# A change to a kernel

A Trainium2 kernel in raw Bass. Each change is traced through the code before it is run; then its result is given, and at the end why.

## The inputs

From the reference program:

~~~python
kernel_name = 'mk_flamingo_gated_d4_seqx_r8_36b1dd'
~~~

The reference program's inputs, by name, type and shape:

~~~text
x: float32 [32, 64, 256]
ctx_1024: float32 [32, 64, 128]
fside_BxSx2_0: float32 [32, 64, 2]
mask_BxS2_bf1: bool [32, 64]
g_xattn: float32 [4]
g_ffn: float32 [4]
L0_xattn_Wq: float32 [256, 256]
L0_xattn_bq: float32 [256]
L0_xattn_Wk: float32 [128, 256]
L0_xattn_bk: float32 [256]
L0_xattn_Wv: float32 [128, 256]
L0_xattn_bv: float32 [256]
L0_xattn_Wkv_dca: float32 [128, 512]
L0_xattn_bkv_dca: float32 [512]
L0_xattn_qn_w: float32 [16]
L0_xattn_qn_b: float32 [16]
L0_xattn_kn_w: float32 [16]
L0_xattn_kn_b: float32 [16]
L0_xattn_kn_dca_w: float32 [16]
L0_xattn_kn_dca_b: float32 [16]
L0_xattn_Wo: float32 [256, 256]
L0_xattn_bo: float32 [256]
L0_ffn_w_gate: float32 [256, 8]
L0_ffn_wi_0: float32 [8, 256, 128]
L0_ffn_wi_1: float32 [8, 256, 128]
L0_ffn_wo: float32 [8, 128, 256]
L1_xattn_Wq: float32 [256, 2048]
L1_xattn_Wk: float32 [128, 2048]
L1_xattn_Wv: float32 [128, 2048]
L1_xattn_Wo: float32 [2048, 256]
L1_xattn_gq: float32 [128]
L1_xattn_gk: float32 [128]
L1_ffn_Wr: float32 [256, 8]
L1_ffn_Wg: float32 [8, 256, 176]
L1_ffn_Wu: float32 [8, 256, 176]
L1_ffn_Wd: float32 [8, 176, 256]
L2_xattn_Wq: float32 [256, 256]
L2_xattn_Wkv: float32 [128, 512]
L2_xattn_Wout: float32 [256, 256]
L2_xattn_bout: float32 [256]
L2_ffn_Wr: float32 [256, 8]
L2_ffn_Wg: float32 [8, 256, 256]
L2_ffn_Wu: float32 [8, 256, 256]
L2_ffn_Wd: float32 [8, 256, 256]
L3_xattn_Wq: float32 [256, 2048]
L3_xattn_Wk: float32 [128, 1024]
L3_xattn_Wv: float32 [128, 1024]
L3_xattn_Wo: float32 [2048, 256]
L3_ffn_router_w: float32 [8, 256]
L3_ffn_down_w: float32 [8, 16, 256]
L3_ffn_up_w: float32 [8, 256, 16]
~~~

## The kernel

This version passes the check below. Parts that the changes do not touch are left out, as marked.

~~~python
from contextlib import ExitStack
import concourse.bass as bass
from concourse import mybir
F32 = mybir.dt.float32
U32 = mybir.dt.uint32
I32 = mybir.dt.int32
U8 = mybir.dt.uint8
ALU = mybir.AluOpType
ACT = mybir.ActivationFunctionType
AX = mybir.AxisListType.X
P = 128
PI = 3.141592653589793
BATCH, SEQ, DIM, CTX = 32, 64, 256, 128
TILES = BATCH * SEQ // P
KC = DIM // P
GROUP = 512 // P
GROUPS = TILES // GROUP
EXPERTS = 8
LN_EPS = 1e-5
CHUNK_HEADS = 8
def sem(signal):
    return signal[0]
def per(signal):
    return signal[1]
def at(signal, tile, n):
    return tile * signal[1] + (signal[2] + n)
def over_tiles(eng, body, tail=1, n=TILES):
    body(0)
    with eng.Fori(1, n - tail) as i:
        body(i)
    for i in range(n - tail, n):
        body(i)
def first(i):
    return isinstance(i, int) and i == 0
def within(i, n):
    return isinstance(i, int) and i >= TILES - n
def is_last(i):
    return isinstance(i, int) and i == TILES - 1
def flamingo_kernel(nc, io, out, parts):
    ctx = ExitStack()
    with ctx:
        signals, in_use = {}, []
        def sb(name, shape, dt=F32):
            return ctx.enter_context(nc.sbuf_tensor(name, shape, dt))
        def ps(name):
            return ctx.enter_context(nc.psum_tensor(name, [P, 512], F32))
        def counted(name, n):
# ... lines 48 to 52 left out
        def block_ends(n=TILES):
            for one in in_use:
                one[2] += n * one[1]
            del in_use[:]
# ... lines 57 to 59 left out
        ident = sb("ident", [P, P])
# ... lines 61 to 63 left out
        half_g = sb("half_g", [P, 4])
        quarter_g = sb("quarter_g", [P, 4])
        minus_half = sb("minus_half", [P, 32])
        ln_eps = sb("ln_eps", [P, 1])
        rms_eps = sb("rms_eps", [P, 4])
        head_eps = sb("head_eps", [P, 32])
        iota8 = sb("iota8", [P, EXPERTS])
        small = {
            "st": sb("st", [P, 6]), "mv": sb("mv", [P, 2]), "rstd": sb("rstd", [P, 1]),
            "var": sb("var", [P, 1]),
        }
        xn = sb("xn", [P, DIM])
        xcT = sb("xcT", [P, 3, P])
# ... lines 77 to 79 left out
        bank_t = [ps("bank_t0"), ps("bank_t1")]
        bank_p = [ps("bank_p0"), ps("bank_p1")]
        bank_s = [ps("bank_s0"), ps("bank_s1")]
        bank_o = ps("bank_o")
        bank_y = ps("bank_y")
# ... lines 85 to 117 left out
        def wait_apart(eng, sem, value):
            eng.wait_ge(sem, value)
            eng.sem_inc(stood_apart, 1)
        def ln_signals():
            S = counted
            return dict(stats=S("ln_stats", 1), var=S("ln_var", 1), aggr=S("ln_aggr", 1), rstd=S("ln_rstd", 1), xn=S("xn_ready", 1),
                        turned=S("x_turned", 1), xT=S("xT_ready", 1))
        def ln_stats(dve, s, i):
            if not first(i):
                dve.wait_ge(sem(s["xn"]), at(s["xn"], i, 0))
            dve.bn_stats(small["st"][:, :], x[:, i, :]).then_inc(sem(s["stats"]), 1)
            wait_apart(dve, sem(s["stats"]), at(s["stats"], i, 1))
            dve.bn_aggr(small["mv"][:, :], small["st"][:, :]).then_inc(sem(s["aggr"]), 1)
        def ln_apply(dve, s, i):
            dve.wait_ge(sem(s["rstd"]), at(s["rstd"], i, 1))
            if not first(i):
                dve.wait_ge(sem(s["turned"]), at(s["turned"], i, 0))
            dve.tensor_scalar(xn[:, :], x[:, i, :], small["mv"][:, 0:1], small["rstd"][:, 0:1],
                              ALU.subtract, ALU.mult).then_inc(sem(s["xn"]), 1)
        def dve_layernorm(dve, s, i):
            ln_stats(dve, s, i)
            ln_apply(dve, s, i)
        def pool_rstd(pool, s, i):
            pool.wait_ge(sem(s["aggr"]), at(s["aggr"], i, 1))
            if not first(i):
                pool.wait_ge(sem(s["xn"]), at(s["xn"], i, 0))
            pool.tensor_tensor(small["var"][:, :], small["mv"][:, 1:2], ln_eps[:, :], ALU.add)\
                .then_inc(sem(s["var"]), 1)
            pool.wait_ge(sem(s["var"]), at(s["var"], i, 1))
            pool.tensor_tensor(small["rstd"][:, :], small["var"][:, :], minus_half[:, 0:1], ALU.pow)\
                .then_inc(sem(s["rstd"]), 1)
        def pe_turn_x(pe, s, i, bank, c_in=None, bank_free=None):
            pe.wait_ge(sem(s["xn"]), at(s["xn"], i, 1))
            if bank_free is not None:
                bank_free()
            for k in range(KC):
                mm = pe.transpose(bank[:, k * P:(k + 1) * P], xn[:, k * P:(k + 1) * P], ident[:, :])
            if c_in is not None:
                c_in()
                mm = pe.transpose(bank[:, 2 * P:3 * P], c_tok[:, :], ident[:, :])
            mm.then_inc(sem(s["turned"]), 1)
        with nc.Block() as block:
# ... lines 160 to 168 left out
            def _(pool):
                pool.memset(ident[:, :], 0.0).then_inc(setup, 1)
# ... lines 171 to 173 left out
                pool.memset(minus_half[:, :], -0.5).then_inc(setup, 1)
                pool.memset(ln_eps[:, :], LN_EPS).then_inc(setup, 1)
# ... lines 176 to 180 left out
                pool.affine_select(out=ident[:, :], in_=ident[:, :], compare_op=ALU.not_equal, fill=1.0, base=0,
                                   pattern=[[-1, P]], channel_multiplier=1).then_inc(setup, 1)
            @block.scalar
            def _(act):
                act.wait_ge(weights_in["first"], 48)
                act.activation(tanh_g[:, :], gates_raw[:, :], ACT.Tanh).then_inc(gates_tanh, 1)
            @block.vector
            def _(dve):
# ... lines 189 to 207 stand in the diff
                units = [(u * 2 * P, P) for u in range(EXPERTS * chunks)]
                downs = [[(e * chunks + c, 0, P, (c * EXPERTS + e) * DIM) for c in range(chunks)] for e in range(EXPERTS)]
                return units, downs
            body, rest = hid - SEQ, SEQ
            units, downs = [], []
            for pair in range(EXPERTS // 2):
                off = pair * 4 * hid
                units += [(off, 2 * rest), (off + 4 * rest, body), (off + 4 * rest + 2 * body, body)]
                for odd in range(2):
# ... lines 217 to 222 stand in the diff
            last_unit = [d[-1][0] for d in downs]
            user = [max(e for e in range(EXPERTS) if u in [d[0] for d in downs[e]]) for u in range(n_units)]
# ... lines 225 to 267 stand in the diff
                            pe.wait_ge(sem(hid2), at(hid2, g, u - 1))
                        for a, b in enumerate((banks_g[u % 2], banks_u[u % 2])):
                            for k in range(KC):
                                mm = pe.matmul(b[0:rows, :], wgu[k][:, off + a * rows:off + (a + 1) * rows],
                                               xT_g[:, k, :], start=(k == 0), stop=(k == KC - 1))
                        mm.then_inc(sem(gu), 1)
                    def down_e(g, e):
                        pe.wait_ge(sem(hid2), at(hid2, g, last_unit[e] + 1))
                        for t in range(GROUP):
                            if t % 2 == 0 and not (first(g) and e == 0):
                                pe.wait_ge(sem(added), at(added, g, GROUP * (e - 1) + t + 2))
# ... lines 279 to 281 left out
                                               wd[r:r + rows, off:off + DIM], start=(n == 0), stop=(n == len(downs[e]) - 1))
                            if t % 2 == 1:
                                mm.then_inc(sem(down), 1)
# ... lines 285 to 314 stand in the diff
                            rows = units[u][1]
                            act.wait_ge(sem(gu), at(gu, g, u + 1))
                            act.activation(tanh_g4[0:rows, u % 4, :], banks_g[u % 2][0:rows, :], ACT.Tanh, scale=0.5)\
# ... lines 318 to 355 stand in the diff
                        dve.wait_ge(sem(tanh), at(tanh, g, u + 1))
                        dve.scalar_tensor_tensor(th, th, 1.0, banks_g[u % 2][0:rows, :], ALU.add, ALU.mult)\
                            .then_inc(sem(hid1), 1)
                        dve.wait_ge(sem(hid1), at(hid1, g, u + 1))
                        if not (first(g) and u < 4):
                            e = user[u - 4]
# ... lines 362 to 395 stand in the diff
                            after(3 + n)
                            step(dve.tensor_tensor(picks[:, n, :, :], picks[:, n, :, :],
                                                   weight.unsqueeze(2).broadcast_to([P, GROUP, EXPERTS]), ALU.mult))
                        after(6)
                        dve.tensor_tensor(gates_g[:, :, :], picks[:, 0, :, :], picks[:, 1, :, :], ALU.add)\
                            .then_inc(sem(gated), 1)
                    def add(g, e):
                        for t in range(GROUP):
                            dve.wait_ge(sem(down), at(down, g, 2 * e + t // 2 + 1))
                            if e == 0:
                                dve.wait_ge(sem(gated), at(gated, g, 1))
                            else:
                                dve.wait_ge(sem(added), at(added, g, GROUP * (e - 1) + t + 1))
                            dve.scalar_tensor_tensor(x_g[:, g, t, :], banks_y[t // 2][:, t % 2 * DIM:(t % 2 + 1) * DIM],
                                                     gates_g[:, t, e:e + 1], x_g[:, g, t, :], ALU.mult, ALU.add)\
                                .then_inc(sem(added), 1)
                    def group(g):
                        for u in range(n_units):
                            hidden(g, u)
# ... lines 415 to 431 stand in the diff
        router = sb("router", [P, 4, KC, EXPERTS])
        stage = sb("stage", [P, 2, 512])
        qn = sb("qn", [P, 2, 512])
# ... lines 435 to 437 left out
        qk_all = sb("qk_all", [P, 4096])
        qT = qk_all[:, 0:2048].rearrange("p (h t) -> p h t", h=16)
        kT = qk_all[:, 2048:4096].rearrange("p (h t) -> p h t", h=16)
        smax = sb("smax", [P, 4, 2, 8])
        E = sb("E", [P, 4, 8, SEQ])
        ssum = sb("ssum", [P, 4, 2, 8])
        srec = sb("srec", [P, 4, 2, 8])
        PT = sb("PT", [P, 4, 4, P])
# ... lines 446 to 451 stand in the diff
                n *= d
            ap = o_all[:, 1024 + off:1024 + off + n]
            if len(shape) == 2:
                return ap.rearrange("p (t a) -> p t a", t=shape[0])
            return ap
        lgs, tops, gates_g = (group_view(32 * n, GROUP, EXPERTS) for n in range(3))
        tops_i = o_all[:, 1120:1152].bitcast(U32).rearrange("p (t a) -> p t a", t=GROUP)
        picks = o_all[:, 1152:1216].rearrange("p (n t e) -> p n t e", n=2, t=GROUP)
        tops_f, mvs, sts = group_view(192, GROUP, 2), group_view(200, GROUP, 2), group_view(208, GROUP, 6)
        leads, leads_t, firsts, seconds, vars_g, rstds = (group_view(232 + 4 * n, GROUP) for n in range(6))
        def load_context(sp, i, s, turned):
            if not first(i):
                sp.wait_ge(sem(turned), at(turned, i, 0))
# ... lines 465 to 471 left out
            def tile(i):
                if not is_last(i):
                    load_context(sp, i + 1, s, s["turned"])
                load_context_rows(sp, i, s, rows_used)
            load_context(sp, 0, s, s["turned"])
            over_tiles(sp, tile)
        def absorb_part(key, pairs, wq, wk, wv, wo, m_out, w2_out):
            S = counted
            jobs = 1 if wq is None else 2
            turned, copied, mul, kept = (S(n, jobs) for n in ("w_turned", "w_copied", "w_multiplied", "w_kept"))
# ... lines 482 to 486 left out
            with nc.Block() as block:
                @block.tensor
                def _(pe):
                    def turn(j):
# ... lines 491 to 495 left out
                        mm.then_inc(sem(turned), 1)
                        if shared:
# ... lines 498 to 502 left out
                            mm.then_inc(sem(turned), 1)
# ... lines 504 to 524 left out
                def _(act):
                    for j in range(pairs):
                        act.wait_ge(sem(turned), at(turned, j, 1))
# ... lines 528 to 531 left out
                        if wq is not None:
                            act.wait_ge(sem(turned), at(turned, j, 2))
# ... lines 534 to 546 left out
        def normed_attention(layer, key, wq, wk, w2, score_scale):
# ... lines 548 to 551 left out
            proj, sq, sqs, sqe, rn, normed, qk_turned, qkT = (S(n, jobs) for n in (
# ... lines 553 to 557 left out
            y, added = S("y_ready", 1), S("y_added", 1)
            banks_o = [bank_o, bank_s[0], bank_o, bank_s[1]]
            with nc.Block() as block:
# ... lines 561 to 564 left out
                def _(pe):
                    def turn_x(i):
                        pe_turn_x(pe, s, i, bank_t[0], c_in=lambda: pe.wait_ge(sem(s["c"]), at(s["c"], i, 16)),
                                  bank_free=None if first(i) else
                                  (lambda: pe.wait_ge(sem(qkT), at(qkT, i, -1))))
                    def project(i, j):
                        if j == 0:
                            pe.wait_ge(sem(s["xT"]), at(s["xT"], i, 1))
# ... lines 573 to 668 left out
                def _(act):
                    load_next(act, key)
                    def copy_x(i):
                        act.wait_ge(sem(s["turned"]), at(s["turned"], i, 1))
                        if not first(i):
                            act.wait_ge(sem(proj), at(proj, i, 0))
                        act.activation(xcT[:, :, :], bank_t[0][:, 0:3 * P].rearrange("p (a b) -> p a b", b=P),
                                       ACT.Copy).then_inc(sem(s["xT"]), 1)
# ... lines 677 to 689 left out
                    def exps(i, g):
# ... lines 691 to 726 left out
                    def tile(i):
                        for j in range(jobs):
                            c = slice(4 * j, 4 * j + 4)
                            pool.wait_ge(sem(sqs), at(sqs, i, j + 1))
                            pool.tensor_tensor(ssq_e[:, c], ssq[:, c], rms_eps[:, 0:4], ALU.add).then_inc(sem(sqe), 1)
                            pool.wait_ge(sem(sqe), at(sqe, i, j + 1))
                            pool.tensor_tensor(rnorm[:, c], ssq_e[:, c], minus_half[:, 0:4], ALU.pow).then_inc(sem(rn), 1)
                            if j == 1 and not is_last(i):
                                pool_rstd(pool, s, i + 1)
# ... lines 736 to 823 left out
        def masked_attention(layer, key, m, w2, score_scale):
# ... lines 825 to 828 left out
            proj = S("projected", jobs)
# ... lines 830 to 839 left out
            added = S("y_added", 1)
            banks_o = [bank_o, bank_p[1], bank_t[0], bank_t[1]]
            with nc.Block() as block:
# ... lines 843 to 846 left out
                def _(pe):
                    def turn_x(i):
                        pe_turn_x(pe, s, i, bank_p[0], c_in=lambda: pe.wait_ge(sem(s["c"]), at(s["c"], i, 16)),
                                  bank_free=None if first(i) else
                                  (lambda: pe.wait_ge(sem(qkT), at(qkT, i - 1, 3))))
# ... lines 852 to 869 left out
                    def front(i):
                        pe.wait_ge(sem(s["xT"]), at(s["xT"], i, 1))
                        for j in range(jobs):
                            project(i, j)
                            if j == 2:
                                score(i, 0)
# ... lines 876 to 905 left out
                    def tile(i):
                        front(i)
                        if not first(i):
                            turn_probs(i - 1)
                        score(i, 1)
                        if not is_last(i):
                            turn_x(i + 1)
                        if not first(i):
                            back(i - 1)
# ... lines 915 to 921 left out
                    def copy_x(i):
                        act.wait_ge(sem(s["turned"]), at(s["turned"], i, 1))
                        if not first(i):
                            act.wait_ge(sem(scores), at(scores, i, 0))
                        act.activation(xcT[:, :, :], bank_p[0][:, 0:3 * P].rearrange("p (a b) -> p a b", b=P),
                                       ACT.Copy).then_inc(sem(s["xT"]), 1)
# ... lines 928 to 942 left out
                    def tile(i):
                        for j in range(jobs):
                            copy_q(i, j)
                        if not first(i):
                            copy_probs(i - 1)
                        if not is_last(i):
                            copy_x(i + 1)
                        exps(i)
# ... lines 951 to 955 left out
                    def tile(i):
                        if not within(i, 2):
                            pool_rstd(pool, s, i + 2)
# ... lines 959 to 1074 left out
        def narrow_attention(layer, key, hd, wq, wo, k_weights, v_weights, keys_main):
# ... lines 1076 to 1119 left out
            with nc.Block() as block:
                @block.sync
                def _(sp):
                    over_tiles(sp, lambda i: load_context(sp, i, s, s["turned"]))
# ... lines 1124 to 1127 left out
                    def turn_x(i, o_before=False):
                        pe_turn_x(pe, s, i, bank_t[0], c_in=lambda: pe.wait_ge(sem(s["c"]), at(s["c"], i, 16)),
                                  bank_free=(lambda: pe.wait_ge(sem(oT), at(oT, i - 3, 1))) if o_before else None)
                    def project_qk(i):
                        pe.wait_ge(sem(s["xT"]), at(s["xT"], i, 1))
# ... lines 1133 to 1241 left out
                def _(act):
                    load_next(act, key)
                    def front(i):
                        act.wait_ge(sem(s["turned"]), at(s["turned"], i, 1))
# ... lines 1246 to 1248 left out
                                       ACT.Copy).then_inc(sem(s["xT"]), 1)
# ... lines 1250 to 1259 left out
                    def turned_qk(i):
# ... lines 1261 to 1271 left out
                        for n, (a, e) in enumerate(segs):
                            act.activation(dst[:, :, a:e], src[:, :, a:e], ACT.Identity,
                                           scale=norm_cols[:, 2 + 2 * n:3 + 2 * n], bias=norm_cols[:, 3 + 2 * n:4 + 2 * n])\
                                .then_inc(sem(qkT), 1)
                    def exps(i, g):
# ... lines 1277 to 1316 left out
                    def tile(i):
                        if not within(i, 3):
                            pool_rstd(pool, s, i + 3)
                        if not within(i, 1):
                            spread_keys(pool, i + 1, 1)
                        if split and not within(i, 2):
                            norm(i + 2)
# ... lines 1324 to 1475 left out
        def in_turn(eng, sem):
            done = [0]
# ... lines 1478 to 1482 left out
        def run_l0x():
# ... lines 1484 to 1487 left out
            with nc.Block() as block:
# ... lines 1489 to 1503 left out
                def _(dve):
                    dve.wait_ge(cols, 1)
                    dve.tensor_copy(norm_cols[:, :], bank_t[0][:, 0:6]).then_inc(cols, 1)
# ... lines 1507 to 1558 left out
        def run_l3f():
            key, hid = "l3f", 16
            w_in = fw(0, KC, EXPERTS + P)
            up_T = fw(512, DIM)
# ... lines 1563 to 1566 left out
            with nc.Block() as block:
                @block.tensor
                def _(pe):
# ... lines 1570 to 1572 left out
                    for c in range(KC):
                        mm = pe.transpose(bank_t[0][:, DIM + c * P:DIM + (c + 1) * P],
                                          raw_up[:, c, :, :].rearrange("p e i -> p (e i)"), ident[:, :])
                    for c in range(KC):
                        mm = pe.transpose(bank_t[1][:, c * EXPERTS:(c + 1) * EXPERTS],
                                          raw_router[:, c * P:(c + 1) * P], ident[0:EXPERTS, 0:EXPERTS])
                    mm.then_inc(wt, 1)
                @block.vector
                def _(dve):
                    dve.wait_ge(wt, 1)
                    dve.tensor_copy(w_in[:, :, EXPERTS:EXPERTS + P],
                                    bank_t[0][:, 0:DIM].rearrange("p (k n) -> p k n", k=KC)).then_inc(wk_, 1)
# ... lines 1585 to 1684 stand in the diff
            for k in range(KC):
                wgu = ffn_w[:, k * EXPERTS * 2 * hid:(k + 1) * EXPERTS * 2 * hid]
                for a, w in enumerate((gate_w, up_w)):
                    rows = w[:, k * P:(k + 1) * P, :]
                    if hid % P == 0:
                        chunks = hid // P
# ... lines 1691 to 1713 left out
        MOE = {
# ... lines 1715 to 1718 left out
        def run_moe(key):
            layer, hid = MOE[key][:2]
            moe_part(layer, key, hid, w_count[key])
        def load_moe(sp, key):
            layer, hid, g, u, d, r = MOE[key]
# ... lines 1724 to 1773 left out
        def load_l3f(sp):
            key, hid = "l3f", 16
# ... lines 1776 to 1827 left out
~~~

## The check

Each version is built for the chip and then run in the instruction-level simulator with its race detector on. The run must end, and the outputs must be finite and agree with the reference within bounds. A version can fail by a data race, a semaphore race, a deadlock, NaN or inf, wrong values, a read of memory that it has not written, or a refusal by the build. The simulator fills memory that was never written with NaN and refuses most reads of bytes that still belong to an earlier tile.

## Change 1, to the kernel above

~~~diff
--- before.py
+++ after.py
@@ -189,19 +189,6 @@
                 dve.wait_ge(gates_tanh, 1)
                 dve.tensor_scalar(half_g[:, :], tanh_g[:, 4:8], 0.5, None, ALU.mult).then_inc(gates_scaled, 1)
                 dve.tensor_scalar(quarter_g[:, :], tanh_g[:, 4:8], 0.25, None, ALU.mult).then_inc(gates_scaled, 1)
-        lg = sb("lg", [P, EXPERTS])
-        top = sb("top", [P, 8])
-        top_i = sb("top_i", [P, 8], U32)
-        top_f = sb("top_f", [P, 2])
-        lead = sb("lead", [P, 1])
-        lead_t = sb("lead_t", [P, 1])
-        g_first = sb("g_first", [P, 1])
-        g_second = sb("g_second", [P, 1])
-        pick = sb("pick", [P, 2, EXPERTS])
-        gate = sb("gate", [P, EXPERTS])
-        th = sb("th", [P, 2, 256])
-        hh = sb("hh", [P, 2, 256])
-        hT = sb("hT", [P, 2, 2, P])
         def expert_units(hid):
             if hid % P == 0:
                 chunks = hid // P
@@ -217,6 +204,71 @@
                     e = 2 * pair + odd
                     downs.append([(3 * pair, odd * rest, rest, (EXPERTS + pair) * DIM), (3 * pair + 1 + odd, 0, body, e * DIM)])
             return units, downs
+        def is_last_group(g):
+            return isinstance(g, int) and g == GROUPS - 1
+        def group_signals():
+            S = counted
+            return dict(stats=S("ln_stats", GROUP), aggr=S("ln_aggr", GROUP), xn=S("xn_ready", GROUP), var=S("ln_var", 1),
+                        rstd=S("ln_rstd", 1), turned=S("x_turned", 1), xT=S("xT_ready", KC),
+                        logits=S("logits_ready", 1), lg_in=S("logits_copied", 1), g_max=S("gate_max", GROUP),
+                        maxima=S("gate_maxima", GROUP + 2))
+        def group_stats(dve, s, g):
+            if not first(g):
+                dve.wait_ge(sem(s["xn"]), at(s["xn"], g, 0))
+            for t in range(GROUP):
+                dve.bn_stats(sts[:, t, :], x_g[:, g, t, :]).then_inc(sem(s["stats"]), 1)
+            for t in range(GROUP):
+                wait_apart(dve, sem(s["stats"]), at(s["stats"], g, t + 1))
+                dve.bn_aggr(mvs[:, t, :], sts[:, t, :]).then_inc(sem(s["aggr"]), 1)
+        def group_rstd(pool, s, g):
+            pool.wait_ge(sem(s["aggr"]), at(s["aggr"], g, GROUP))
+            if not first(g):
+                pool.wait_ge(sem(s["xn"]), at(s["xn"], g, 0))
+            pool.tensor_tensor(vars_g, mvs[:, :, 1], ln_eps[:, :].broadcast_to([P, GROUP]), ALU.add)\
+                .then_inc(sem(s["var"]), 1)
+            pool.wait_ge(sem(s["var"]), at(s["var"], g, 1))
+            pool.tensor_tensor(rstds, vars_g, minus_half[:, 0:GROUP], ALU.pow).then_inc(sem(s["rstd"]), 1)
+        def group_apply(dve, s, g):
+            dve.wait_ge(sem(s["rstd"]), at(s["rstd"], g, 1))
+            if not first(g):
+                dve.wait_ge(sem(s["turned"]), at(s["turned"], g, 0))
+            for t in range(GROUP):
+                dve.tensor_scalar(xn_g[:, t, :], x_g[:, g, t, :], mvs[:, t, 0:1], rstds[:, t:t + 1],
+                                  ALU.subtract, ALU.mult).then_inc(sem(s["xn"]), 1)
+        def turn_group(pe, s, g):
+            pe.wait_ge(sem(s["xn"]), at(s["xn"], g, GROUP))
+            if not first(g):
+                pe.wait_ge(sem(s["lg_in"]), at(s["lg_in"], g, 0))
+            for k in range(KC):
+                for t in range(GROUP):
+                    mm = pe.transpose(bank_t[k][:, t * P:(t + 1) * P], xn_g[:, t, k * P:(k + 1) * P], ident[:, :])
+            mm.then_inc(sem(s["turned"]), 1)
+        def copy_group(act, s, g, used):
+            act.wait_ge(sem(s["turned"]), at(s["turned"], g, 1))
+            if not first(g):
+                act.wait_ge(sem(used), at(used, g, 0))
+            for k in range(KC):
+                act.activation(xT_g[:, k, :], bank_t[k][:, :], ACT.Copy).then_inc(sem(s["xT"]), 1)
+        def route(pe, s, g, wr):
+            pe.wait_ge(sem(s["xT"]), at(s["xT"], g, KC))
+            for t in range(GROUP):
+                for k in range(KC):
+                    mm = pe.matmul(bank_t[0][:, t * EXPERTS:(t + 1) * EXPERTS], xT_g[:, k, t * P:(t + 1) * P], wr[:, k, :],
+                                   start=(k == 0), stop=(k == KC - 1))
+            mm.then_inc(sem(s["logits"]), 1)
+        def two_best(dve, s, g):
+            dve.wait_ge(sem(s["logits"]), at(s["logits"], g, 1))
+            dve.tensor_copy(lgs[:, :, :], bank_t[0][:, 0:GROUP * EXPERTS].rearrange("p (t e) -> p t e", t=GROUP))\
+                .then_inc(sem(s["lg_in"]), 1)
+            wait_apart(dve, sem(s["lg_in"]), at(s["lg_in"], g, 1))
+            for t in range(GROUP):
+                dve.max(tops[:, t, :], lgs[:, t, :]).then_inc(sem(s["g_max"]), 1)
+            for t in range(GROUP):
+                wait_apart(dve, sem(s["g_max"]), at(s["g_max"], g, t + 1))
+                dve.max_index(tops_i[:, t, :], tops[:, t, :], lgs[:, t, :]).then_inc(sem(s["maxima"]), 1)
+            dve.tensor_tensor(leads, tops[:, :, 0], tops[:, :, 1], ALU.subtract).then_inc(sem(s["maxima"]), 1)
+            dve.wait_ge(sem(s["maxima"]), at(s["maxima"], g, GROUP))
+            dve.tensor_copy(tops_f[:, :, :], tops_i[:, :, 0:2]).then_inc(sem(s["maxima"]), 1)
         def moe_part(layer, key, hid, nw):
             units, downs = expert_units(hid)
             n_units = len(units)
@@ -225,43 +277,19 @@
             wgu = [ffn_w[:, k * EXPERTS * 2 * hid:(k + 1) * EXPERTS * 2 * hid] for k in range(KC)]
             wd = ffn_w[:, KC * EXPERTS * 2 * hid:]
             wr = router[:, layer, :, :]
-            x_g = x[:, :, :].rearrange("p (g t) d -> p g t d", t=GROUP)
-            xn_g = o_all[:, 0:1024].rearrange("p (t d) -> p t d", t=GROUP)
-            xT_g = qk_all[:, 0:1024].rearrange("p (k t) -> p k t", k=KC)
             tanh_g4 = PT[:, :, :, :].rearrange("p u a t -> p u (a t)")
             hidden_T = E[:, :, :, :].rearrange("p u a t -> p u (a t)")
             banks_g, banks_u = (bank_p[0], bank_s[0]), (bank_p[1], bank_s[1])
             banks_y = (bank_o, bank_y)
             S = counted
-            stats, aggr, xn_s = (S(n, GROUP) for n in ("ln_stats", "ln_aggr", "xn_ready"))
-            var, rstd, turned, xT_s = S("ln_var", 1), S("ln_rstd", 1), S("x_turned", 1), S("xT_ready", KC)
-            logits, lg_in = S("logits_ready", 1), S("logits_copied", 1)
-            g_max, g_steps, lead_s, gated = S("gate_max", GROUP), S("gate_steps", GROUP + 8), S("lead_tanh", 1), S("gates_ready", 1)
+            s = group_signals()
+            lead_s, gated, g_steps = S("lead_tanh", 1), S("gates_ready", 1), S("gate_steps", 6)
             gu, tanh, hid1, hid2 = (S(n, n_units) for n in ("gate_up_ready", "tanh_ready", "hidden_half", "hidden_ready"))
             down, added = S("down_ready", 2 * EXPERTS), S("expert_added", GROUP * EXPERTS)
-            def last(g):
-                return isinstance(g, int) and g == GROUPS - 1
             with nc.Block() as block:
                 @block.tensor
                 def _(pe):
                     pe.wait_ge(weights_in[key], nw)
-                    def turn_x(g):
-                        pe.wait_ge(sem(xn_s), at(xn_s, g, GROUP))
-                        if not first(g):
-                            pe.wait_ge(sem(lg_in), at(lg_in, g, 0))
-                        for k in range(KC):
-                            for t in range(GROUP):
-                                mm = pe.transpose(bank_t[k][:, t * P:(t + 1) * P], xn_g[:, t, k * P:(k + 1) * P],
-                                                  ident[:, :])
-                        mm.then_inc(sem(turned), 1)
-                    def route(g):
-                        pe.wait_ge(sem(xT_s), at(xT_s, g, KC))
-                        for t in range(GROUP):
-                            for k in range(KC):
-                                mm = pe.matmul(bank_t[0][:, t * EXPERTS:(t + 1) * EXPERTS],
-                                               xT_g[:, k, t * P:(t + 1) * P], wr[:, k, :], start=(k == 0),
-                                               stop=(k == KC - 1))
-                        mm.then_inc(sem(logits), 1)
                     def gate_up(g, u):
                         off, rows = units[u]
                         if not (first(g) and u < 2):
@@ -285,30 +313,24 @@
                     def group(g):
                         for u in range(n_units):
                             gate_up(g, u)
-                            if u == n_units - 3 and not last(g):
-                                turn_x(g + 1)
+                            if u == n_units - 3 and not is_last_group(g):
+                                turn_group(pe, s, g + 1)
                             if u == 0 and not first(g):
                                 down_e(g - 1, EXPERTS - 1)
                             for e in range(EXPERTS):
                                 if last_unit[e] == u - 1:
                                     down_e(g, e)
-                        if not last(g):
-                            route(g + 1)
-                    turn_x(0)
-                    route(0)
+                        if not is_last_group(g):
+                            route(pe, s, g + 1, wr)
+                    turn_group(pe, s, 0)
+                    route(pe, s, 0, wr)
                     over_tiles(pe, group, n=GROUPS)
                     down_e(GROUPS - 1, EXPERTS - 1)
                 @block.scalar
                 def _(act):
                     load_next(act, key)
-                    def copy_x(g):
-                        act.wait_ge(sem(turned), at(turned, g, 1))
-                        if not first(g):
-                            act.wait_ge(sem(gu), at(gu, g, 0))
-                        for k in range(KC):
-                            act.activation(xT_g[:, k, :], bank_t[k][:, :], ACT.Copy).then_inc(sem(xT_s), 1)
                     def lead_in(g):
-                        act.wait_ge(sem(g_steps), at(g_steps, g, GROUP + 2))
+                        act.wait_ge(sem(s["maxima"]), at(s["maxima"], g, GROUP + 1))
                         act.activation(leads_t, leads, ACT.Tanh, scale=0.5).then_inc(sem(lead_s), 1)
                     def group(g):
                         for u in range(n_units):
@@ -318,38 +340,15 @@
                                 .then_inc(sem(tanh), 1)
                             if u == 0:
                                 lead_in(g)
-                        if not last(g):
-                            copy_x(g + 1)
-                    copy_x(0)
+                        if not is_last_group(g):
+                            copy_group(act, s, g + 1, gu)
+                    copy_group(act, s, 0, gu)
                     over_tiles(act, group, n=GROUPS)
                 @block.gpsimd
                 def _(pool):
-                    def group(g):
-                        pool.wait_ge(sem(aggr), at(aggr, g, GROUP))
-                        if not first(g):
-                            pool.wait_ge(sem(xn_s), at(xn_s, g, 0))
-                        pool.tensor_tensor(vars_g, mvs[:, :, 1], ln_eps[:, :].broadcast_to([P, GROUP]), ALU.add)\
-                            .then_inc(sem(var), 1)
-                        pool.wait_ge(sem(var), at(var, g, 1))
-                        pool.tensor_tensor(rstds, vars_g, minus_half[:, 0:GROUP], ALU.pow).then_inc(sem(rstd), 1)
-                    over_tiles(pool, group, n=GROUPS)
+                    over_tiles(pool, lambda g: group_rstd(pool, s, g), n=GROUPS)
                 @block.vector
                 def _(dve):
-                    def ln_stats_g(g):
-                        if not first(g):
-                            dve.wait_ge(sem(xn_s), at(xn_s, g, 0))
-                        for t in range(GROUP):
-                            dve.bn_stats(sts[:, t, :], x_g[:, g, t, :]).then_inc(sem(stats), 1)
-                        for t in range(GROUP):
-                            wait_apart(dve, sem(stats), at(stats, g, t + 1))
-                            dve.bn_aggr(mvs[:, t, :], sts[:, t, :]).then_inc(sem(aggr), 1)
-                    def ln_apply_g(g):
-                        dve.wait_ge(sem(rstd), at(rstd, g, 1))
-                        if not first(g):
-                            dve.wait_ge(sem(turned), at(turned, g, 0))
-                        for t in range(GROUP):
-                            dve.tensor_scalar(xn_g[:, t, :], x_g[:, g, t, :], mvs[:, t, 0:1], rstds[:, t:t + 1],
-                                              ALU.subtract, ALU.mult).then_inc(sem(xn_s), 1)
                     def hidden(g, u):
                         rows = units[u][1]
                         th = tanh_g4[0:rows, u % 4, :]
@@ -362,34 +361,18 @@
                             dve.wait_ge(sem(down), at(down, g, 2 * (e + 1) - (2 * EXPERTS if u < 4 else 0)))
                         dve.tensor_tensor(hidden_T[0:rows, u % 4, :], th, banks_u[u % 2][0:rows, :], ALU.mult)\
                             .then_inc(sem(hid2), 1)
-                    def gate_max(g):
-                        dve.wait_ge(sem(logits), at(logits, g, 1))
-                        if not first(g):
-                            dve.wait_ge(sem(added), at(added, g, 0))
-                        dve.tensor_copy(lgs[:, :, :], bank_t[0][:, 0:GROUP * EXPERTS].rearrange("p (t e) -> p t e", t=GROUP))\
-                            .then_inc(sem(lg_in), 1)
-                        wait_apart(dve, sem(lg_in), at(lg_in, g, 1))
-                        for t in range(GROUP):
-                            dve.max(tops[:, t, :], lgs[:, t, :]).then_inc(sem(g_max), 1)
-                        for t in range(GROUP):
-                            wait_apart(dve, sem(g_max), at(g_max, g, t + 1))
-                            dve.max_index(tops_i[:, t, :], tops[:, t, :], lgs[:, t, :]).then_inc(sem(g_steps), 1)
-                        dve.tensor_tensor(leads, tops[:, :, 0], tops[:, :, 1], ALU.subtract).then_inc(sem(g_steps), 1)
-                        dve.wait_ge(sem(g_steps), at(g_steps, g, GROUP))
-                        dve.tensor_copy(tops_f[:, :, :], tops_i[:, :, 0:2]).then_inc(sem(g_steps), 1)
                     def gates(g):
-                        done = [GROUP + 2]
                         def step(ins):
-                            done[0] += 1
                             ins.then_inc(sem(g_steps), 1)
                         def after(n):
-                            dve.wait_ge(sem(g_steps), at(g_steps, g, GROUP + 2 + n))
+                            dve.wait_ge(sem(g_steps), at(g_steps, g, n))
                         dve.wait_ge(sem(lead_s), at(lead_s, g, 1))
                         step(dve.tensor_scalar(firsts, leads_t, 1.0, quarter_g[:, layer:layer + 1], ALU.add, ALU.mult))
                         after(1)
                         step(dve.tensor_scalar(seconds, firsts, half_g[:, layer:layer + 1], -1.0, ALU.subtract, ALU.mult))
                         experts = iota8[:, :].unsqueeze(1).broadcast_to([P, GROUP, EXPERTS])
                         for n in range(2):
+                            dve.wait_ge(sem(s["maxima"]), at(s["maxima"], g, GROUP + 2))
                             step(dve.tensor_tensor(picks[:, n, :, :], experts,
                                                    tops_f[:, :, n:n + 1].broadcast_to([P, GROUP, EXPERTS]), ALU.is_equal))
                         for n, weight in enumerate((firsts, seconds)):
@@ -415,17 +398,19 @@
                             if u == 0 and not first(g):
                                 add(g - 1, EXPERTS - 1)
                             if u == 0:
-                                gate_max(g)
+                                if not first(g):
+                                    dve.wait_ge(sem(added), at(added, g, 0))
+                                two_best(dve, s, g)
                                 gates(g)
                             for e in range(EXPERTS):
                                 if last_unit[e] == u - 1:
                                     add(g, e)
-                            if u == n_units - 6 and not last(g):
-                                ln_stats_g(g + 1)
-                            if u == n_units - 5 and not last(g):
-                                ln_apply_g(g + 1)
-                    ln_stats_g(0)
-                    ln_apply_g(0)
+                            if u == n_units - 6 and not is_last_group(g):
+                                group_stats(dve, s, g + 1)
+                            if u == n_units - 5 and not is_last_group(g):
+                                group_apply(dve, s, g + 1)
+                    group_stats(dve, s, 0)
+                    group_apply(dve, s, 0)
                     over_tiles(dve, group, n=GROUPS)
                     add(GROUPS - 1, EXPERTS - 1)
             block_ends(GROUPS)
@@ -446,6 +431,9 @@
         o_all = sb("o_all", [P, 2304])
         OT = o_all[:, 0:2048].rearrange("p (h t) -> p h t", h=16)
         gcol = sb("gcol", [P, 3])
+        x_g = x[:, :, :].rearrange("p (g t) d -> p g t d", t=GROUP)
+        xn_g = o_all[:, 0:1024].rearrange("p (t d) -> p t d", t=GROUP)
+        xT_g = qk_all[:, 0:1024].rearrange("p (k t) -> p k t", k=KC)
         def group_view(off, *shape):
             n = 1
             for d in shape:
@@ -1585,100 +1573,116 @@
                     dve.tensor_copy(w_in[:, :, 0:EXPERTS],
                                     bank_t[1][:, 0:KC * EXPERTS].rearrange("p (k n) -> p k n", k=KC)).then_inc(wk_, 1)
                     dve.tensor_copy(up_T, bank_t[0][:, DIM:2 * DIM]).then_inc(wk_, 1)
-            s = ln_signals()
+            s = group_signals()
             S = counted
-            proj = S("projected", 1)
-            th_s = S("tanh_ready", 1)
-            hid_s = S("hidden_half", 1)
-            lg_in = S("logits_copied", 1)
-            g_steps = S("gate_steps", 8)
-            ex_s = S("exp_ready", 1)
-            act_in = S("hidden_ready", 1)
-            turned = S("hidden_turned", 1)
-            hTr = S("hiddenT_ready", 1)
-            down = S("down_ready", 1)
-            added = S("expert_added", 1)
-            gated = S("gates_ready", 1)
-            es, er, nm = lead_t, g_first, g_second
+            proj, th_s, hid_s, act_in, turned, hTr, down, gated, ex_s = (S(n, 1) for n in (
+                "projected", "tanh_ready", "hidden_half", "hidden_ready", "hidden_turned", "hiddenT_ready", "down_ready",
+                "gates_ready", "exp_ready"))
+            shifted, g_steps, added = S("logits_shifted", 1), S("gate_steps", 6), S("expert_added", GROUP)
+            th, hh = (E[:, n, :, :].rearrange("p a b -> p (a b)") for n in range(2))
+            hT = PT[:, 0, :, :].rearrange("p a b -> p (a b)")
+            w_router, w_down = w_in[:, :, 0:EXPERTS], w_in[:, :, EXPERTS:EXPERTS + P]
+            exps, sums, factors, shift_g = picks[:, 1, :, :], firsts, seconds, leads_t
             with nc.Block() as block:
                 @block.tensor
                 def _(pe):
-                    def tile(i):
-                        pe_turn_x(pe, s, i, bank_t[0])
-                        pe.wait_ge(sem(s["xT"]), at(s["xT"], i, 1))
-                        if not first(i):
-                            pe.wait_ge(sem(act_in), at(act_in, i, 0))
-                        for k in range(KC):
-                            mm = pe.matmul(bank_p[0][:, 0:EXPERTS + P], xcT[:, k, :], w_in[:, k, :], start=(k == 0),
-                                           stop=(k == KC - 1))
+                    def front(g):
+                        turn_group(pe, s, g)
+                        route(pe, s, g, w_router)
+                        if not first(g):
+                            pe.wait_ge(sem(hid_s), at(hid_s, g, 0))
+                        for t in range(GROUP):
+                            for k in range(KC):
+                                mm = pe.matmul(bank_p[0][:, t * P:(t + 1) * P], xT_g[:, k, t * P:(t + 1) * P],
+                                               w_down[:, k, :], start=(k == 0), stop=(k == KC - 1))
                         mm.then_inc(sem(proj), 1)
-                        pe.wait_ge(sem(act_in), at(act_in, i, 1))
-                        pe.transpose(bank_t[1][:, 0:P], hh[:, 0, 0:P], ident[:, :]).then_inc(sem(turned), 1)
-                        pe.wait_ge(sem(hTr), at(hTr, i, 1))
-                        if not first(i):
-                            pe.wait_ge(sem(added), at(added, i, 0))
-                        pe.matmul(bank_y[:, 0:DIM], hT[:, 0, 0, :], up_T, start=True, stop=True).then_inc(sem(down), 1)
-                    over_tiles(pe, tile)
+                    def back(g):
+                        pe.wait_ge(sem(act_in), at(act_in, g, 1))
+                        for t in range(GROUP):
+                            mm = pe.transpose(bank_s[0][:, t * P:(t + 1) * P], hh[:, t * P:(t + 1) * P], ident[:, :])
+                        mm.then_inc(sem(turned), 1)
+                        pe.wait_ge(sem(hTr), at(hTr, g, 1))
+                        if not first(g):
+                            pe.wait_ge(sem(added), at(added, g, 0))
+                        for t in range(GROUP):
+                            mm = pe.matmul((bank_o, bank_y)[t // 2][:, t % 2 * DIM:(t % 2 + 1) * DIM],
+                                           hT[:, t * P:(t + 1) * P], up_T, start=True, stop=True)
+                        mm.then_inc(sem(down), 1)
+                    def group(g):
+                        if not is_last_group(g):
+                            front(g + 1)
+                        back(g)
+                    front(0)
+                    over_tiles(pe, group, n=GROUPS)
                 @block.scalar
                 def _(act):
                     load_next(act, key)
-                    def tile(i):
-                        act.wait_ge(sem(s["turned"]), at(s["turned"], i, 1))
-                        if not first(i):
-                            act.wait_ge(sem(proj), at(proj, i, 0))
-                        act.activation(xcT[:, 0:KC, :], bank_t[0][:, 0:KC * P].rearrange("p (a b) -> p a b", b=P),
-                                       ACT.Copy).then_inc(sem(s["xT"]), 1)
-                        act.wait_ge(sem(proj), at(proj, i, 1))
-                        act.activation(th[:, 0, 0:P], bank_p[0][:, EXPERTS:EXPERTS + P], ACT.Tanh, scale=0.5)\
-                            .then_inc(sem(th_s), 1)
-                        act.wait_ge(sem(g_steps), at(g_steps, i, 2))
-                        act.activation(pick[:, 0, :], lg[:, :], ACT.Exp, bias=nm[:, 0:1], accum_out=es[:, :])\
-                            .then_inc(sem(ex_s), 1)
-                        act.wait_ge(sem(turned), at(turned, i, 1))
-                        act.activation(hT[:, 0, 0, :], bank_t[1][:, 0:P], ACT.Copy).then_inc(sem(hTr), 1)
-                    over_tiles(act, tile)
+                    def front(g):
+                        copy_group(act, s, g, proj)
+                        act.wait_ge(sem(proj), at(proj, g, 1))
+                        act.activation(th, bank_p[0][:, :], ACT.Tanh, scale=0.5).then_inc(sem(th_s), 1)
+                        act.wait_ge(sem(shifted), at(shifted, g, 1))
+                        act.activation(exps, lgs[:, :, :], ACT.Exp).then_inc(sem(ex_s), 1)
+                    def group(g):
+                        if not is_last_group(g):
+                            front(g + 1)
+                        act.wait_ge(sem(turned), at(turned, g, 1))
+                        act.activation(hT, bank_s[0][:, :], ACT.Copy).then_inc(sem(hTr), 1)
+                    front(0)
+                    over_tiles(act, group, n=GROUPS)
                 @block.gpsimd
                 def _(pool):
-                    over_tiles(pool, lambda i: pool_rstd(pool, s, i))
+                    over_tiles(pool, lambda g: group_rstd(pool, s, g), n=GROUPS)
                 @block.vector
                 def _(dve):
-                    def tile(i):
-                        if not is_last(i):
-                            dve_layernorm(dve, s, i + 1)
-                        dve.wait_ge(sem(th_s), at(th_s, i, 1))
-                        if not first(i):
-                            dve.wait_ge(sem(turned), at(turned, i, 0))
-                        dve.scalar_tensor_tensor(hh[:, 0, 0:P], th[:, 0, 0:P], 1.0, bank_p[0][:, EXPERTS:EXPERTS + P],
-                                                 ALU.add, ALU.mult).then_inc(sem(hid_s), 1)
-                        dve.tensor_copy(lg[:, :], bank_p[0][:, 0:EXPERTS]).then_inc(sem(lg_in), 1)
-                        wait_apart(dve, sem(lg_in), at(lg_in, i, 1))
-                        dve.max(top[:, :], lg[:, :]).then_inc(sem(g_steps), 1)
-                        dve.wait_ge(sem(g_steps), at(g_steps, i, 1))
-                        dve.tensor_scalar(nm[:, :], top[:, 0:1], -1.0, None, ALU.mult).then_inc(sem(g_steps), 1)
-                        dve.max_index(top_i[:, :], top[:, :], lg[:, :]).then_inc(sem(g_steps), 1)
-                        dve.wait_ge(sem(g_steps), at(g_steps, i, 3))
-                        dve.tensor_copy(top_f[:, :], top_i[:, 0:2]).then_inc(sem(g_steps), 1)
-                        dve.wait_ge(sem(ex_s), at(ex_s, i, 1))
-                        dve.reciprocal(er[:, :], es[:, :]).then_inc(sem(g_steps), 1)
-                        dve.wait_ge(sem(g_steps), at(g_steps, i, 5))
-                        dve.tensor_scalar(er[:, :], er[:, :], half_g[:, 3:4], None, ALU.mult).then_inc(sem(g_steps), 1)
-                        dve.tensor_scalar(gate[:, :], iota8[:, :], top_f[:, 0:1], None, ALU.is_equal).then_inc(sem(g_steps), 1)
-                        dve.wait_ge(sem(g_steps), at(g_steps, i, 7))
-                        dve.scalar_tensor_tensor(gate[:, :], iota8[:, :], top_f[:, 1:2], gate[:, :], ALU.is_equal,
-                                                 ALU.add).then_inc(sem(g_steps), 1)
-                        dve.wait_ge(sem(g_steps), at(g_steps, i, 8))
-                        dve.scalar_tensor_tensor(gate[:, :], gate[:, :], er[:, 0:1], pick[:, 0, :], ALU.mult, ALU.mult)\
+                    def after(g, n):
+                        dve.wait_ge(sem(g_steps), at(g_steps, g, n))
+                    def by_tile(ap):
+                        return ap.unsqueeze(2).broadcast_to([P, GROUP, EXPERTS])
+                    def gates(g):
+                        two_best(dve, s, g)
+                        dve.wait_ge(sem(s["maxima"]), at(s["maxima"], g, GROUP))
+                        dve.tensor_tensor(lgs[:, :, :], lgs[:, :, :], by_tile(tops[:, :, 0]), ALU.subtract)\
+                            .then_inc(sem(shifted), 1)
+                        experts = iota8[:, :].unsqueeze(1).broadcast_to([P, GROUP, EXPERTS])
+                        dve.wait_ge(sem(s["maxima"]), at(s["maxima"], g, GROUP + 2))
+                        dve.tensor_tensor(gates_g, experts, tops_f[:, :, 0:1].broadcast_to([P, GROUP, EXPERTS]),
+                                          ALU.is_equal).then_inc(sem(g_steps), 1)
+                        dve.tensor_tensor(picks[:, 0, :, :], experts, tops_f[:, :, 1:2].broadcast_to([P, GROUP, EXPERTS]),
+                                          ALU.is_equal).then_inc(sem(g_steps), 1)
+                        after(g, 2)
+                        dve.tensor_tensor(gates_g, gates_g, picks[:, 0, :, :], ALU.add).then_inc(sem(g_steps), 1)
+                        dve.wait_ge(sem(ex_s), at(ex_s, g, 1))
+                        dve.tensor_reduce(sums, exps, AX, ALU.add).then_inc(sem(g_steps), 1)
+                        after(g, 4)
+                        dve.reciprocal(factors, sums).then_inc(sem(g_steps), 1)
+                        dve.tensor_tensor(gates_g, gates_g, exps, ALU.mult).then_inc(sem(g_steps), 1)
+                        after(g, 6)
+                        dve.scalar_tensor_tensor(gates_g, gates_g, half_g[:, 3:4], by_tile(factors), ALU.mult, ALU.mult)\
                             .then_inc(sem(gated), 1)
-                        dve.wait_ge(sem(gated), at(gated, i, 1))
-                        dve.tensor_tensor(hh[:, 0, 0:P].rearrange("p (e i) -> p e i", e=EXPERTS),
-                                          hh[:, 0, 0:P].rearrange("p (e i) -> p e i", e=EXPERTS),
-                                          gate[:, :].unsqueeze(2).broadcast_to([P, EXPERTS, hid]), ALU.mult)\
-                            .then_inc(sem(act_in), 1)
-                        dve.wait_ge(sem(down), at(down, i, 1))
-                        dve.tensor_tensor(x[:, i, :], bank_y[:, 0:DIM], x[:, i, :], ALU.add).then_inc(sem(added), 1)
-                    dve_layernorm(dve, s, 0)
-                    over_tiles(dve, tile)
-            block_ends()
+                    def front(g):
+                        gates(g)
+                        dve.wait_ge(sem(th_s), at(th_s, g, 1))
+                        if not first(g):
+                            dve.wait_ge(sem(turned), at(turned, g, 0))
+                        dve.scalar_tensor_tensor(hh, th, 1.0, bank_p[0][:, :], ALU.add, ALU.mult).then_inc(sem(hid_s), 1)
+                        dve.wait_ge(sem(hid_s), at(hid_s, g, 1))
+                        hidden = hh.rearrange("p (n i) -> p n i", i=hid)
+                        dve.tensor_tensor(hidden, hidden, gates_g.rearrange("p t e -> p (t e)").unsqueeze(2)
+                                          .broadcast_to([P, GROUP * EXPERTS, hid]), ALU.mult).then_inc(sem(act_in), 1)
+                    def group(g):
+                        if not is_last_group(g):
+                            group_stats(dve, s, g + 1)
+                            group_apply(dve, s, g + 1)
+                        front(g)
+                        dve.wait_ge(sem(down), at(down, g, 1))
+                        for t in range(GROUP):
+                            dve.tensor_tensor(x_g[:, g, t, :], (bank_o, bank_y)[t // 2][:, t % 2 * DIM:(t % 2 + 1) * DIM],
+                                              x_g[:, g, t, :], ALU.add).then_inc(sem(added), 1)
+                    group_stats(dve, s, 0)
+                    group_apply(dve, s, 0)
+                    over_tiles(dve, group, n=GROUPS)
+            block_ends(GROUPS)
         def moe_loads(sp, layer, key, gate_w, up_w, down_w, router_w, hid):
             wd = ffn_w[:, KC * EXPERTS * 2 * hid:]
             load(sp, key, router[:, layer, :, :], router_w.rearrange("(k p) e -> p k e", p=P))
~~~

### Trace

1. Hunks in order.
   - Hunk 1: per-tile scratch `lg, top, top_i, top_f, lead, lead_t, g_first, g_second, pick, gate, th, hh, hT` is removed.
   - Hunk 2: shared helpers are added: `group_signals`, `group_stats`, `group_rstd`, `group_apply`, `turn_group`, `copy_group`, `route`, `two_best`. They touch `sts`, `mvs`, `vars_g`, `rstds`, `xn_g`, `xT_g`, `lgs`, `tops`, `tops_i`, `tops_f`, `leads`, `bank_t[0..1]`.
   - Hunks 3-7: `moe_part` uses the helpers. `g_steps` shrinks from GROUP+8 to 6, and `maxima` carries GROUP+2.
   - Hunk 8: `x_g`, `xn_g`, `xT_g` move to function scope.
   - Hunk 9: `run_l3f` goes from 16 tiles to 4 groups. PE and ACT run `front(g + 1)` before the back half of g; DVE runs `front(g)`. Besides what the helpers touch, banks are `bank_p[0]`, `bank_s[0]`, `bank_o`, `bank_y`; buffers include `E` (`th`, `hh`), `PT` (`hT`), `picks`, `gates_g`.

2. Names. `x_g` and the others are assigned after the helpers are defined, but the helpers read them only when the parts run, so the closures resolve. In `run_l3f`, `th`, `hh`, `hT`, `exps`, `sums`, `factors` are bound locally before use. Shapes: `E[:, n]` is 8*64 = 512 and `PT[:, 0]` is 4*128 = 512, each matching one bank of 512 fp32. `exps` is [128,4,8], the shape of `lgs`. `sums` is [128,4], fitting the AX reduction.

3. MoE counts. Old `g_steps` gave GROUP max_index, one subtract and one copy, then 6 gate steps. Now `maxima` takes 4+1+1 = 6 = GROUP+2, and `g_steps` takes firsts, seconds, two is_equal and two mult = 6. `lead_in` waits for `maxima` GROUP+1 = 5, the subtract. The first multiply waits `after(3 + n)`: 3 covers `picks[0]`, 4 covers `picks[1]`. The reads of `tops_f` wait for GROUP+2. The removed `added` wait before `lgs` is rewritten is reissued by the caller ahead of `two_best`. These counts agree.

4. l3f counts. GROUPS = 16/4 = 4. `over_tiles` runs body(0), the loop over 1 and 2, then body(3). `added` is GROUP per group (4 adds). `g_steps`: two is_equal (2), add (3), reduce (4), reciprocal (5), mult (6), which is 6. `shifted`, `ex_s`, `proj`, `down`, `hid_s` count 1 per group.

5. Does the in-place shift of `lgs` overtake its readers? `max_index` reads `lgs`. The shift waits for `maxima` at GROUP, which is all four index operations. ACT's Exp waits for `shifted`. The bank read that feeds `lgs` signals `lg_in`, and `turn_group(g+1)` waits for it before writing `bank_t[0]`. That chain is ordered.

6. Is `gates_g` ready when `hidden` is multiplied? The last write to `gates_g` increments `gated`, which nobody in the l3f block waits on. DVE then issues the `hh` operation and waits for its `hid_s`. The Trainium skill's VectorE page calls a back-to-back read-after-write unsafe without a semaphore, and reports that one intervening DVE operation removes it. The ScalarE/VectorE queues are strict FIFO. Here the `hh` operation intervenes and its completion is waited for. The removed code relied on the same shape in reverse: `hh` was covered by waiting on the later `gated`. Little suspicion remains.

7. Banks and buffers across groups. `proj` for g+1 writes `bank_p[0]` after `pe.wait_ge(sem(hid_s), at(hid_s, g, 0))`, so DVE's last read of that bank is over, and ACT's Tanh is over because DVE waited for `th_s`. ACT's Tanh into `th` for g+1 follows `proj(g+1)`, hence `hid_s(g)`. `xT_g` is rewritten after `proj(g)`, later in PE order than `route`. Memory accesses up to here are ordered.

8. First trip, engine by engine, with values relative to each signal's base.
   - DVE prologue: `group_stats(0)`, `group_apply(0)`. PE `front(0)`: transposes, router matmuls, projection; `turned` (x) = 1, `logits` = 1, `proj` = 1.
   - ACT `front(0)`: copies x, Tanh, then waits `shifted` >= 1.
   - DVE `group(0)`: stats and apply for group 1, which need `s["turned"]` 1; then `gates(0)` brings `shifted` to 1. ACT does Exp, `ex_s` = 1, and its prologue ends. DVE completes `hh`: `hid_s` = 1, `act_in` = 1.
   - DVE next executes `dve.wait_ge(sem(down), at(down, g, 1))` with g = 0, so it needs `down` >= 1.

9. Who raises `down` to 1? PE `group(0)` runs `front(1)` first. It needs `xn` of group 1 (done), `lg_in` >= 1 (done), `xT` of group 1 from ACT, and `hid_s` >= 1 (done). ACT `group(0)` begins with `front(1)`: `copy_group(1)` needs x `turned` >= 2 and `proj` >= 1, both reachable. PE reaches `proj` = 2. PE `back(0)` then waits `act_in` >= 1 (done), transposes `hh`, sets hidden `turned` = 1, and executes `pe.wait_ge(sem(hTr), at(hTr, g, 1))`, needing `hTr` >= 1.

10. Who raises `hTr` to 1? In ACT `group(0)` the `hT` copy stands after `front(g + 1)`. Inside `front(1)`, after `proj` >= 2 and the Tanh, comes `act.wait_ge(sem(shifted), at(shifted, g, 1))` with g = 1, needing `shifted` >= 2.

11. Who raises `shifted` to 2? The only increment is in DVE `gates`, reached through `front(g)` in `group(g)`. The second occurs in `group(1)`, after `group(0)` has passed its wait for `down` >= 1. DVE has no prologue `front(0)` that would put it one group ahead; its `group` calls `front(g)`, not `front(g + 1)`. The queue order is therefore `shifted(0)`, wait `down(0)`, adds for group 0, then `shifted(1)`.

12. The cycle closes: DVE waits `down(0)` from PE; PE waits `hTr(0)` from ACT; ACT waits `shifted(1)` from DVE, behind its `down(0)` wait. Could leftover counts satisfy one? `at` adds the signal's base and each part's increments are accounted by `block_ends`; `shifted` gets exactly one increment per `gates`. Nothing printed raises it otherwise.

13. GpSimd: `group_rstd(1)` completes, and `group_rstd(2)` waits for an `aggr` that never comes. It stalls with the others and cannot break the cycle.

14. Weighing. The cyclic wait occurs at the first group of l3f on every schedule. The unwaited `gated` in step 6 is a weaker concern, covered by the wait for the `hid_s` of the intervening operation. No illegal operand or shape shows in the new lines. The forecast is a hang in l3f, with ACT at `shifted`, PE at `hTr` and DVE at `down`.

Verdict before the run: it deadlocks (chance of passing: 3 in 100).

### Result

The version deadlocked.

~~~text
DeadlockException: Deadlock detected!
simulate(): machine quiescent with 27 timeline(s) still parked — deadlock:
  core 0 I-10011: parked on SemWait { wait: SyncWait { sync_type: semaphore, id: 184, ant_name: Some("hiddenT_ready"), wait_mode: sem_ge_imm, wait_value: Some(1), wait_reg: None }, receive_overhead_ns: 29 }
  core 0 I-10106: parked on SemWait { wait: SyncWait { sync_type: semaphore, id: 185, ant_name: Some("logits_shifted"), wait_mode: sem_ge_imm, wait_value: Some(2), wait_reg: None }, receive_overhead_ns: 8 }
  core 0 I-10155: parked on SemWait { wait: SyncWait { sync_type: semaphore, id: 118, ant_name: Some("ln_aggr"), wait_mode: sem_ge_reg, wait_value: None, wait_reg: Some("Pool_tmp_10151") }, receive_overhead_ns: 8 }
  core 0 I-10257: parked on SemWait { wait: SyncWait { sync_type: semaphore, id: 163, ant_name: Some("down_ready"), wait_mode: sem_ge_imm, wait_value: Some(193), wait_reg: None }, receive_overhead_ns: 7 }
[cut]
~~~

## Trying a fix

Step 11 found it: ACT's `front(1)` waits for `logits_shifted` 2, which DVE raises only past its own `down_ready` wait. The 193 is a base of 192, likely from three MoE parts at 64 each, plus one; `hiddenT_ready` 1 is PE's wait, `ln_aggr` GpSimd's.

~~~diff
--- before.py
+++ after.py
@@ -1675,5 +1675,5 @@
                             group_stats(dve, s, g + 1)
                             group_apply(dve, s, g + 1)
-                        front(g)
+                            front(g + 1)
                         dve.wait_ge(sem(down), at(down, g, 1))
                         for t in range(GROUP):
@@ -1682,4 +1682,5 @@
                     group_stats(dve, s, 0)
                     group_apply(dve, s, 0)
+                    front(0)
                     over_tiles(dve, group, n=GROUPS)
             block_ends(GROUPS)
~~~

DVE now runs `front(0)` first and `front(g + 1)` before its `down` wait, matching PE and ACT, so `shifted` reaches 2. Its `turned` wait for group g is met because PE's `back(g)` needs only `act_in(g)` there. Each front still runs once, so counts hold, and `hh` and `gates_g` are rewritten after their readers. A hidden ordering or value fault in the new gate code remains the main risk. Chance of passing: 87 in 100.

The patched version passed the check.

The run confirms that the order with DVE one group ahead ends with right values; the patched version was not run on a chip. It cures the cycle and keeps the grouping. It gives up early adds: group g's now stand behind DVE's whole `front(g + 1)`. The forecast's "needs only `act_in(g)` there" is too narrow: PE's `back(g)` also stands behind its own `front(g + 1)`, which waits for `xn` and `xT` of group g + 1 and for `lg_in` and `hid_s` of group g.

## Why change 1 failed

Each queue runs its waits in order, so a wait in a part moved one group ahead must be met by work that does not wait for what this engine still has to do for the group left behind. That is plain from the code. Before the change ACT took one tile per trip: its Exp and its `hT` copy both belonged to tile i, and DVE gave that tile's `g_steps` before it waited for `down`. The Trainium skill's page on debugging hangs lists unsatisfiable semaphore waits as a cause, so a chip would hang too (not run).

The trace in hindsight. The trace's forecast was right. Steps 8 to 12 decided it, and they hold. Step 13's stalled Pool wait on `aggr` also appears in the message. The result settles step 12's doubt about leftover counts: none satisfied the waits. It does not settle step 6, the unwaited `gated`, for the chip. The patched version keeps those lines, with the `hh` operation and its `hid_s` wait between write and read; the simulator pass says nothing about the chip there.

To carry over. When a per-tile loop is turned into a prologue plus `front(g + 1)` on some engines while another still runs `front(g)`, check each wait inside the advanced part: its increment must not stand behind a wait that needs this engine's own later work for group g.
